# A change to a kernel

A Trainium2 kernel in raw Bass. Each change is traced through the code before it is run; then its result is given, and at the end why.

## The inputs

From the reference program:

~~~python
kernel_name = 'mk_dlrm_tower_d1_rec_r8_42e1bf'
~~~

The reference program's inputs, by name, type and shape:

~~~text
r_dense_t: float32 [2048, 256]
ids: int32 [2048, 26]
tbl_0: float32 [1250, 64]
tbl_1: float32 [12500, 64]
tbl_2: float32 [1000, 64]
tbl_3: float32 [1250, 64]
tbl_4: float32 [12500, 64]
tbl_5: float32 [1000, 64]
tbl_6: float32 [1000, 64]
tbl_7: float32 [125000, 64]
tbl_8: float32 [125000, 64]
tbl_9: float32 [12500, 64]
tbl_10: float32 [1250, 64]
tbl_11: float32 [125000, 64]
tbl_12: float32 [1250, 64]
tbl_13: float32 [12500, 64]
tbl_14: float32 [1000, 64]
tbl_15: float32 [1000, 64]
tbl_16: float32 [1250, 64]
tbl_17: float32 [12500, 64]
tbl_18: float32 [12500, 64]
tbl_19: float32 [1000, 64]
tbl_20: float32 [1250, 64]
tbl_21: float32 [1250, 64]
tbl_22: float32 [1000, 64]
tbl_23: float32 [1250, 64]
tbl_24: float32 [1000, 64]
tbl_25: float32 [1250, 64]
W_top1: float32 [768, 512]
b_top1: float32 [512]
W_top2: float32 [512, 256]
b_top2: float32 [256]
W_top3: float32 [256, 1]
L0_rec_Wd: float32 [128, 256]
L0_rec_gd: float32 [128]
L0_rec_bd: float32 [128]
L0_rec_Ws: float32 [128, 64]
L0_rec_gs: float32 [128]
L0_rec_bs: float32 [128]
L0_rec_Wsi: float32 [32, 26]
L0_rec_gsi: float32 [32]
L0_rec_bsi: float32 [32]
L0_rec_Wl: float32 [512, 528]
L0_rec_gl: float32 [512]
L0_rec_bl: float32 [512]
~~~

## The kernel

This version passes the check below. Parts that the changes do not touch are left out, as marked.

~~~python
import concourse.bass as bass
from concourse import mybir
from contextlib import ExitStack
F32 = mybir.dt.float32
I32 = mybir.dt.int32
ALU = mybir.AluOpType
ACT = mybir.ActivationFunctionType
AX = mybir.AxisListType
B, DENSE, NF, D, E, P = 2048, 256, 26, 64, 128, 32
MAXD, DIMS = 512, 384
H1, H2 = 512, 256
EPS = 1e-5
BLK = 128
NBLK = B // BLK
STEPS = 4
ROWS = 128
FULL = 4
# ... lines 18 to 20 left out
UNITS = REG // 2
COLS = 1 + UNITS * (FULL + 1)
SPS = 2 * COLS
# ... lines 24 to 26 left out
SQ = 4
TC = P + 2
NS = NBLK * STEPS
SIDE = 2 * P + 2
# ... lines 31 to 33 left out
KT = 5
KL = ZROWS - 128 * (KT - 1)
ZK = DIMS // 128
DK = DENSE // 128
DMA = 16
# ... lines 39 to 56 left out
def dlrm_kernel(nc, dense_t, ids, row_base, tables, ws_t, gs, bs, wsi_t, wd_t, gd, bd, wl_pairs,
                g_of_p, g_of_q, b_of_p, b_of_q, is_p, is_q, identity, gl, bl, w1, b1, w2, b2, w3, out):
    ctx = ExitStack()
    def sb(name, shape, dt=F32):
        return ctx.enter_context(nc.sbuf_tensor(name, shape, dt))
    def pb(name, shape):
        return ctx.enter_context(nc.psum_tensor(name, shape, F32))
    def sem(name):
        return ctx.enter_context(nc.semaphore(name))
    with ctx:
        ident = sb("ident", [128, 128])
        feature_id = sb("feature_id", [ROWS, NBLK * BGA], I32)
        rows = [sb(f"rows{k}", [ROWS, GATHERS[k]], I32) for k in range(STEPS)]
        base = sb("base", [ROWS, GA], I32)
        wc = sb("wc", [2 * D, E])
        wcg = sb("wcg", [2 * D, E])
        wc_e = sb("wc_e", [E, 2 * D])
        gram_w = sb("gram_w", [2 * D, 2 * D])
        NPROJ = FULL + 1 + STEPS * (1 + UNITS)
        proj = sb("proj", [ROWS, NPROJ, P])
        proj_mean = sb("proj_mean", [ROWS, NPROJ])
        gs_b = sb("gs_b", [2 * D, E])
        bs_b = sb("bs_b", [NF, E])
        y_bias = sb("y_bias", [E, P])
        wd = sb("wd", [128, DK, E])
        wd_mean = sb("wd_mean", [128, DK])
# ... lines 83 to 90 stand in the diff
        bp = sb("bp", [128, KT])
        bq = sb("bq", [128, KT])
        isp = sb("isp", [128, KT, P])
        isq = sb("isq", [128, KT, P])
        coef = sb("coef", [128, 4, KT])
        fold = sb("fold", [128, KT, SIDE])
        fold_q = sb("fold_q", [128, KT, P])
        w1_s = sb("w1_s", [128, ZK + DK, H1])
        gl_c = sb("gl_c", [128, ZK])
        bl_c = sb("bl_c", [128, ZK])
        b1_c = sb("b1_c", [128, H1 // 128])
        b1_f = sb("b1_f", [128, H1 // 128])
        w2_s = sb("w2_s", [128, H1 // 128, H2])
        b2_c = sb("b2_c", [128, H2 // 128])
        w3_s = sb("w3_s", [128, H2 // 128])
        emb = [sb(f"emb{k}", [ROWS, GATHERS[k], D]) for k in range(STEPS)]
        emb_t = [sb(f"emb_t{i}", [2 * D, GA // 2 * ROWS]) for i in range(2)]
        quad = sb("quad", [ROWS, GA, D])
        var = sb("var", [ROWS, GA])
        eps = sb("eps", [128, 1])
        std = sb("std", [ROWS, GA])
        rstd = sb("rstd", [ROWS, GA])
        emb_r = [sb(f"emb_r{i}", [ROWS, REG, D]) for i in range(2)]
        emb_s = sb("emb_s", [ROWS, 2, D])
        mix = [sb(f"mix{i}", [2 * D, COLS * P]) for i in range(2)]
        y = sb("y", [E, SPS, P])
        ysq = sb("ysq", [E, SPS, P])
        yvar = sb("yvar", [E, SPS])
        ystd = sb("ystd", [E, SPS])
        yrstd = sb("yrstd", [E, SPS])
# ... lines 121 to 130 stand in the diff
        zc = sb("zc", [BLK, ZROWS])
        zk = sb("zk", [128, KT, BLK])
        stats = sb("stats", [BLK, 6])
        mv = sb("mv", [BLK, 2])
        zstd = sb("zstd", [BLK, 1])
        zrstd = sb("zrstd", [BLK, 1])
        zshift = sb("zshift", [BLK, 1])
        z = sb("z", [BLK, DIMS])
# ... lines 139 to 145 stand in the diff
        ps_y = pb("ps_y", [128, 1024])
        ps_z = pb("ps_z", [128, 512])
        ps_a = pb("ps_a", [128, 512])
# ... lines 149 to 156 stand in the diff
        mlp_w_in = sem("mlp_w_in")
        dense_x_in = sem("dense_x_in")
        dense_h_in = sem("dense_h_in")
        gathered = [sem(f"gathered{k}") for k in range(STEPS)]
        out_done = sem("out_done")
        prep_dve = sem("prep_dve")
        prep_pe = sem("prep_pe")
        prep_act = sem("prep_act")
# ... lines 165 to 181 left out
        yrstd_ready = sem("yrstd_ready")
        v_ready = sem("v_ready")
        gram_psum = sem("gram_psum")
# ... lines 185 to 194 stand in the diff
        zt_ready = sem("zt_ready")
        zc_ready = sem("zc_ready")
        zk_psum = sem("zk_psum")
# ... lines 198 to 207 left out
        h1_psum = sem("h1_psum")
        h1_ready = sem("h1_ready")
        h2_psum = sem("h2_psum")
# ... lines 211 to 218 stand in the diff
                engine.wait_ge(semaphore, count)
        def blocks(engine, body):
            body(0, True, False)
            body(1, False, False)
            with engine.Fori(2, NBLK - 1) as b:
                body(b, False, False)
            body(NBLK - 1, False, True)
        block = ctx.enter_context(nc.Block())
        @block.sync
# ... lines 228 to 237 stand in the diff
            sp.dma_start(gl_c[:, :], gl).then_inc(mlp_w_in, DMA)
            sp.dma_start(bl_c[:, :], bl).then_inc(mlp_w_in, DMA)
            sp.dma_start(b1_c[:, :], b1).then_inc(mlp_w_in, DMA)
            sp.dma_start(b2_c[:, :], b2).then_inc(mlp_w_in, DMA)
            def dense_for_x(b):
                sp.wait_ge(x_psum, b)
                sp.dma_start(dense_x[:, :, :], dense_t[:, :, bass.ds(b * BLK, BLK)]).then_inc(dense_x_in, DMA)
            def body(b, first, last):
                if first:
                    dense_for_x(1)
                if not last:
# ... lines 249 to 265 stand in the diff
            def body(b, first, last):
                for k in range(STEPS):
                    n, at = GATHERS[k], sum(GATHERS[:k])
                    if not first:
                        pool.wait_ge(gathered[k], n * DMA * b)
                    pool.tensor_tensor(rows[k][:, :], feature_id[:, bass.ds(b * BGA + at, n)],
                                       base[:, 0:n], ALU.add).then_inc(rows_ready, 1)
                    if not first and k == 0:
                        pool.wait_ge(special_ready, b)
                    elif not first:
# ... lines 276 to 278 left out
                    for g in range(n):
                        pool.indirect_dma_start(
                            out=emb[k][:, g, :], out_offset=None, in_=tables,
                            in_offset=bass.IndirectOffsetOnAxis(ap=rows[k][:, g:g + 1], axis=0),
                        ).then_inc(gathered[k], DMA)
# ... lines 284 to 300 stand in the diff
                n = GATHERS[k] // 2 * ROWS
                nc.scalar.copy(emb_t[par][:, 0:n], ps_t[:, 0:n]).then_inc(emb_t_ready, 1)
            def copy_mix(s, par):
                act.wait_ge(mix_psum, s + 1)
                wait(act, y_psum, 2 * s - 2)
                nc.scalar.copy(mix[par][:, :], ps_m[:, :]).then_inc(mix_ready, 1)
            def std_emb(s, k):
                act.wait_ge(var_ready, s + 1)
                wait(act, rstd_ready, s)
                n = GATHERS[k]
                nc.scalar.activation(std[:, 0:n], var[:, 0:n], ACT.Sqrt, bias=eps[:, 0:1],
                                     scale=1.0 / E).then_inc(std_ready, 1)
            def std_y(s):
                act.wait_ge(yvar_ready, s + 1)
                wait(act, yrstd_ready, s)
# ... lines 316 to 324 stand in the diff
                nc.scalar.activation(zstd[:, :], mv[:, 1:2], ACT.Sqrt, bias=eps[:, 0:1]).then_inc(zstd_ready, 1)
            def square_y(s, h):
                act.wait_ge(y_ready, 2 * s + 1 + h)
                if h == 0:
                    wait(act, yvar_ready, s)
                c = slice(h * SPS // 2, (h + 1) * SPS // 2)
                nc.scalar.activation(ysq[:, c, :], y[:, c, :], ACT.Square).then_inc(ysq_ready, 1)
            def copy_gram(s, b, k):
                act.wait_ge(gram_psum, s + 1)
                if k == 0:
                    wait(act, zc_ready, b)
                src = ps_z[:, 0:SPS // SQ * TC].rearrange("p (g q) -> p q g", q=TC)
# ... lines 337 to 344 stand in the diff
                nc.scalar.copy(zk[:, 0:4, :], ps_a[:, :].rearrange("p (t s) -> p t s", t=4))
                nc.scalar.copy(zk[0:KL, KT - 1, :], ps_b[0:KL, 0:BLK]).then_inc(zk_ready, 1)
            def normalise_z(b):
                act.wait_ge(zshift_ready, b + 1)
                wait(act, z_t_psum, b)
                nc.scalar.activation(z[:, :], ps_a[:, 0:DIMS], ACT.Identity, bias=zshift[:, 0:1],
                                     scale=zrstd[:, 0:1]).then_inc(z_ready, 1)
            def copy_z_t(b):
                act.wait_ge(z_t_psum, b + 1)
                wait(act, h1_psum, b)
                nc.scalar.copy(z_t[:, :, :], ps_b[:, 0:DIMS].rearrange("p (t s) -> p t s", t=ZK)).then_inc(z_t_ready, 1)
            def relu_h1(b):
                act.wait_ge(h1_psum, b + 1)
                wait(act, h2_psum, b)
                for m in range(H1 // 128):
                    last = nc.scalar.activation(h1[:, m, :], ps_a[:, m * BLK:(m + 1) * BLK], ACT.Relu,
                                                bias=b1_f[:, m:m + 1])
# ... lines 362 to 367 stand in the diff
                                                bias=b2_c[:, m:m + 1])
# ... lines 369 to 396 stand in the diff
                            copy_emb_t(i + 3, (k + 3) % STEPS, (k + 1) % 2)
                        copy_mix(i + 1, (k + 1) % 2)
                        if not first:
                            copy_zk(b - 1)
                    if not (last and k >= 2):
                        std_emb(i + 2, (k + 2) % STEPS)
                    if k == 0:
                        if b2:
                            relu_h2(b - 2)
# ... lines 406 to 411 stand in the diff
                    if k != 3:
                        std_y(i)
                    if k != 1 and not (last and k == 3):
                        copy_mix(i + 1, (k + 1) % 2)
                    if k == 0:
                        if b2:
# ... lines 418 to 420 left out
                    if k == 2 and not first:
                        std_z(b - 1)
                    if k > 0:
                        copy_gram(i - 1, b, k - 1)
                    elif not first:
# ... lines 426 to 435 stand in the diff
            copy_gram(NS - 1, b, STEPS - 1)
            relu_h2(b - 1)
# ... lines 438 to 441 left out
            copy_z_t(b)
# ... lines 443 to 446 left out
        def _(dve):
            def quad_form(s, k):
                dve.wait_ge(q_psum, s + 1)
                wait(dve, var_ready, s)
                n = GATHERS[k]
                nc.vector.tensor_tensor(quad[:, 0:n, :], ps_q[:, 0:n * D].rearrange("r (g d) -> r g d", d=D),
                                        emb[k][:, :, :], ALU.mult).then_inc(quad_ready, 1)
            def sum_quad(s, k):
                wait(dve, std_ready, s)
                dve.wait_ge(quad_ready, s + 1)
                n = GATHERS[k]
                nc.vector.tensor_reduce(var[:, 0:n], quad[:, 0:n, :], AX.X, ALU.add).then_inc(var_ready, 1)
            def scale_emb(s, b, k, par):
# ... lines 460 to 464 left out
                wait(dve, mix_psum, s - 1)
                dve.wait_ge(rstd_ready, s + 1)
                nc.vector.tensor_tensor(emb_r[par][:, :, :], emb[k][:, 0:REG, :],
                                        rstd[:, 0:REG].unsqueeze(2).to_broadcast([ROWS, REG, D]),
                                        ALU.mult).then_inc(emb_r_ready, 1)
            def scale_special(b):
                dve.wait_ge(rstd_ready, 4 * b + 1)
                wait(dve, mix_psum, 4 * b)
                nc.vector.tensor_tensor(emb_s[:, :, :], emb[0][:, REG:GA, :],
                                        rstd[:, REG:GA].unsqueeze(2).to_broadcast([ROWS, GA - REG, D]),
                                        ALU.mult).then_inc(special_ready, 1)
            def bias_y(s, h):
                if h == 0:
                    wait(dve, v_ready, s)
# ... lines 479 to 481 left out
                nc.vector.tensor_tensor(y[:, h * n:(h + 1) * n, :], src,
                                        y_bias[:, :].unsqueeze(1).to_broadcast([E, n, P]),
                                        ALU.add).then_inc(y_ready, 1)
            def sum_squares(s):
                dve.wait_ge(ysq_ready, 2 * s + 2)
                nc.vector.tensor_reduce(yvar[:, :], ysq[:, :, :], AX.X, ALU.add).then_inc(yvar_ready, 1)
            def normalise_y(s, b, k, par):
                wait(dve, gram_psum, s - 1)
                dve.wait_ge(x_ready, b + 1)
                xk = x[:, :].rearrange("e (j k g) -> e k g j", j=SQ, k=STEPS)[:, k]
                nc.vector.tensor_copy(v[par][:, :, P].rearrange("e (g j) -> e g j", j=SQ), xk)
# ... lines 493 to 495 left out
                nc.vector.tensor_tensor(v[par][:, :, 0:P], y[:, :, :],
                                        yrstd[:, :].unsqueeze(2).to_broadcast([E, SPS, P]),
                                        ALU.mult).then_inc(v_ready, 1)
            def scale_x(b):
# ... lines 500 to 511 stand in the diff
                nc.vector.tensor_copy(zc[:, SIDE_END - 2:SIDE_END - 1], ps_sum).then_inc(sumx_ready, 1)
            def transpose_gram(b):
                dve.wait_ge(gram_ready, 4 * b + 4)
                wait(dve, zc_ready, b)
                nc.vector.transpose(zt[:, :], gram[:, 0:P, :].rearrange("p q g -> p (q g)")).then_inc(zt_ready, 1)
                wait(dve, zk_psum, b)
# ... lines 518 to 523 left out
            def stats_z(b):
                dve.wait_ge(z_psum, b + 1)
                nc.vector.bn_stats(stats[:, :], ps_a[:, :]).then_inc(stats_ready, 1)
# ... lines 527 to 529 left out
            def shift_z(b):
                dve.wait_ge(zstd_ready, b + 1)
                wait(dve, z_ready, b)
                nc.vector.reciprocal(zrstd[:, :], zstd[:, :]).then_inc(zrstd_ready, 1)
                dve.wait_ge(zrstd_ready, b + 1)
                nc.vector.tensor_scalar(zshift[:, :], zrstd[:, :], mv[:, 0:1], -1.0, ALU.mult,
                                        ALU.mult).then_inc(zshift_ready, 1)
            done = [0]
            def link(instruction):
                done[0] += 1
# ... lines 540 to 546 stand in the diff
            nc.vector.memset(zc[:, SIDE_END - 1:SIDE_END], 1.0)
            nc.vector.memset(v[0][:, :, P + 1], 1.0)
# ... lines 549 to 555 stand in the diff
            assert done[0] == DVE_WC
            link(nc.vector.tensor_tensor(wcg[:, :], wc[:, :], gs_b[:, :], ALU.mult))
            dve.wait_ge(prep_pe, PE_GRAM)
# ... lines 559 to 564 stand in the diff
                                         proj_mean[:, :].unsqueeze(2).to_broadcast([ROWS, NPROJ, P]), ALU.subtract))
            assert done[0] == DVE_PROJ
            dve.wait_ge(x_w_in, 3 * DMA)
            link(nc.vector.tensor_reduce(wd_mean[:, :], wd[:, :, :], AX.X, ALU.add))
            link(nc.vector.scalar_tensor_tensor(
                wd[:, :, :], wd_mean[:, :].unsqueeze(2).to_broadcast([128, DK, E]), -1.0 / E, wd[:, :, :],
                ALU.mult, ALU.add))
            assert done[0] == DVE_WD
            quad_form(0, 0)
# ... lines 574 to 585 stand in the diff
            def fold_norm_over_p():
                dve.wait_ge(wl_in, 7 * DMA)
                a = coef[:, :, :]
                nc.vector.tensor_tensor(a[:, 0], bq[:, :], gp[:, :], ALU.mult)
                nc.vector.tensor_tensor(a[:, 1], bp[:, :], gq[:, :], ALU.mult)
                nc.vector.tensor_tensor(a[:, 2], gp[:, :], gq[:, :], ALU.mult)
                link(nc.vector.tensor_tensor(a[:, 3], bp[:, :], bq[:, :], ALU.mult))
                link(nc.vector.tensor_tensor(fold_q[:, :, :], isq[:, :, :],
                                             a[:, 1].unsqueeze(2).to_broadcast([128, KT, P]), ALU.mult))
                link(nc.vector.tensor_tensor(fold[:, :, P:2 * P], isp[:, :, :],
                                             a[:, 0].unsqueeze(2).to_broadcast([128, KT, P]), ALU.mult))
                link(nc.vector.tensor_tensor(fold[:, :, P:2 * P], fold[:, :, P:2 * P], fold_q[:, :, :], ALU.add))
                nc.vector.tensor_scalar(fold[:, :, SIDE - 1], a[:, 3], float(E), None, ALU.mult)
                nc.vector.tensor_copy(fold[0:P, KT - 1, SIDE - 2:SIDE - 1], bp[0:P, KT - 1:KT])
                link(nc.vector.tensor_scalar(fold[0:P, KT - 1, 0:P], ident[0:P, 0:P], gp[0:P, KT - 1:KT], None, ALU.mult))
                assert done[0] == DVE_FOLD
            def fold_norm_over_z():
                dve.wait_ge(prep_pe, PE_B1)
                link(nc.vector.tensor_tensor(b1_f[:, :], ps_a[:, 0:H1 // 128], b1_c[:, :], ALU.add))
                assert done[0] == DVE_B1
                for kt in range(ZK - 1):
                    nc.vector.tensor_scalar(w1_s[:, kt, :], w1_s[:, kt, :], gl_c[:, kt:kt + 1], None, ALU.mult)
                link(nc.vector.tensor_scalar(w1_s[:, ZK - 1, :], w1_s[:, ZK - 1, :], gl_c[:, ZK - 1:ZK], None, ALU.mult))
                assert done[0] == DVE_W1
            def scale_wl():
                dve.wait_ge(prep_pe, PE_FOLD)
                link(nc.vector.tensor_tensor(wl[:, :, :], wl[:, :, :],
                                             coef[:, 2, :].unsqueeze(2).to_broadcast([128, KT, MAXD]), ALU.mult))
                assert done[0] == DVE_WL
            def body(b, first, last):
                b2 = not isinstance(b, int) or b >= 2
                for k in range(STEPS):
                    i = 4 * b + k
                    bias_y(i, 0)
                    bias_y(i, 1)
                    if not (last and k >= 2):
                        sum_quad(i + 2, (k + 2) % STEPS)
                    if k == 2:
                        copy_sumx(b)
# ... lines 625 to 630 stand in the diff
                    if k == 0 and not last:
                        scale_x(b + 1)
                    if k == 2 and not first:
                        shift_z(b - 1)
                    if k == 3 and not last:
# ... lines 636 to 651 stand in the diff
            shift_z(NBLK - 1)
        @block.tensor
        def _(pe):
            mm = nc.tensor.matmul
            def transpose_emb(s, b, k):
                pe.wait_ge(gathered[k], GATHERS[k] * DMA * (b + 1))
                wait(pe, emb_t_ready, s)
                for t in range(GATHERS[k] // 2):
                    last = nc.tensor.transpose(ps_t[:, t * ROWS:(t + 1) * ROWS],
                                               emb[k][:, 2 * t:2 * t + 2, :].rearrange("r g d -> r (g d)"),
                                               ident[:, :])
                last.then_inc(emb_t_psum, 1)
            def apply_gram_w(s, k, par):
                pe.wait_ge(emb_t_ready, s + 1)
                wait(pe, quad_ready, s)
# ... lines 667 to 670 left out
            def project(s, b, k, par):
                pe.wait_ge(emb_r_ready, s + 1)
                pe.wait_ge(special_ready, b + 1)
                wait(pe, mix_ready, s)
# ... lines 675 to 680 left out
                first = FULL + 1 + k * (1 + UNITS)
# ... lines 682 to 685 left out
            def expand(s, par):
                pe.wait_ge(mix_ready, s + 1)
                for h in range(2):
                    wait(pe, y_ready, 2 * s - 1 + h)
                    mm(ps_y[:, h * 512:(h + 1) * 512], wcg[h * D:(h + 1) * D, :], mix[par][h * D:(h + 1) * D, :],
                       start=True, stop=True).then_inc(y_psum, 1)
            def gram_v(s, par):
                pe.wait_ge(v_ready, s + 1)
                wait(pe, gram_ready, s)
                for g in range(SPS // SQ):
                    for j in range(SQ):
                        m = SQ * g + j
                        last = mm(ps_z[32 * j:32 * j + 32, g * TC:(g + 1) * TC], v[par][:, m, 0:P],
                                  v[par][:, m, :], start=True, stop=True)
                last.then_inc(gram_psum, 1)
            def project_x(b):
                pe.wait_ge(dense_x_in, DMA * (b + 1))
# ... lines 703 to 719 stand in the diff
                nc.tensor.transpose(ps_b[0:KL, 0:BLK], zc[:, 128 * (KT - 1):ZROWS], ident[:, :]).then_inc(zk_psum, 1)
            def z_first(b):
                pe.wait_ge(zk_ready, b + 1)
                for t in range(3):
                    mm(ps_a[:, :], zk[:, t, :], wl[:, t, :], start=(t == 0), stop=False)
            def z_second(b):
                for t in range(3, KT):
                    rows = 128 if t < KT - 1 else KL
                    last = mm(ps_a[:, :], zk[0:rows, t, :], wl[0:rows, t, :], start=False, stop=(t == KT - 1))
                last.then_inc(z_psum, 1)
            def transpose_z(b, x_blocks):
                pe.wait_ge(z_ready, b + 1)
                pe.wait_ge(sumx_ready, x_blocks)
                for t in range(ZK):
                    last = nc.tensor.transpose(ps_b[:, t * BLK:(t + 1) * BLK], z[:, t * 128:(t + 1) * 128], ident[:, :])
                last.then_inc(z_t_psum, 1)
            def top1(b, half):
                if half == 0:
                    pe.wait_ge(z_t_ready, b + 1)
                    pe.wait_ge(dense_h_in, DMA * (b + 1))
                for m in range(half * 2, half * 2 + 2):
                    for kt in range(ZK + DK):
                        rhs = z_t[:, kt, :] if kt < ZK else dense_h[:, kt - ZK, :]
                        last = mm(ps_a[:, m * BLK:(m + 1) * BLK], w1_s[:, kt, m * 128:(m + 1) * 128], rhs,
                                  start=(kt == 0), stop=(kt == ZK + DK - 1))
                if half == 1:
                    last.then_inc(h1_psum, 1)
            def top2(b):
                pe.wait_ge(h1_ready, b + 1)
                n = H1 // 128
                for m in range(H2 // 128):
                    for kt in range(n):
                        last = mm(ps_a[:, m * BLK:(m + 1) * BLK], w2_s[:, kt, m * 128:(m + 1) * 128], h1[:, kt, :],
                                  start=(kt == 0), stop=(kt == n - 1))
                last.then_inc(h2_psum, 1)
            def top3(b):
# ... lines 756 to 772 stand in the diff
            pe.wait_ge(prep_dve, DVE_WC)
            nc.tensor.transpose(ps_a[:, 0:2 * D], wc[:, :], ident[:, :]).then_inc(prep_pe, 1)
            pe.wait_ge(prep_act, ACT_WCE)
# ... lines 776 to 788 stand in the diff
            pe.wait_ge(prep_dve, DVE_YBIAS)
            def body(b, first, last):
                b2 = not isinstance(b, int) or b >= 2
                for k in range(STEPS):
                    i = 4 * b + k
                    expand(i, k % 2)
                    if k == 0:
                        if b2:
                            top2(b - 2)
                        if not last:
# ... lines 799 to 821 stand in the diff
                        if not first:
                            if isinstance(b, int) and b == 1:
                                pe.wait_ge(prep_dve, DVE_WL)
                                pe.wait_ge(prep_act, ACT_FOLD)
# ... lines 826 to 834 stand in the diff
            b = NBLK - 1
            gram_v(NS - 1, (NS - 1) % 2)
            top2(b - 1)
            top3(b - 1)
            transpose_z_pairs(b, NBLK)
            z_first(b)
            z_second(b)
            transpose_z(b, NBLK)
            top1(b, 0)
            top1(b, 1)
            top2(b)
            top3(b)
def kernel(**inputs):
    import numpy as np
# ... lines 849 to 854 left out
    wl = f("L0_rec_Wl")
    gsi, bsi = f("L0_rec_gsi"), f("L0_rec_bsi")
    wl_pairs = np.zeros((128, KT, MAXD), wl.dtype)
    of_p = np.zeros((128, KT), np.int64)
    of_q = np.zeros((128, KT), np.int64)
    is_p = np.zeros((128, KT, P), np.float32)
    is_q = np.zeros((128, KT, P), np.float32)
    b_of_p, b_of_q = np.zeros((2, 128, KT), bsi.dtype)
# ... lines 863 to 866 left out
        b_of_p[r, t], b_of_q[r, t] = bsi[p], bsi[q]
        is_p[r, t, p] = is_q[r, t, q] = 1.0
# ... lines 869 to 885 left out
    wsi_t = f("L0_rec_Wsi").T
    proj = np.zeros((ROWS, FULL + 1 + STEPS * (1 + UNITS), P), wsi_t.dtype)
    for k in range(STEPS):
        for h in range(2):
            first = SPS * k + COLS * h
# ... lines 891 to 906 left out
    w1 = f("W_top1")
    arrays = {
# ... lines 909 to 916 left out
        "wd_t": k_tiles(f("L0_rec_Wd").T),
# ... lines 918 to 921 left out
        "g_of_q": gsi[of_q],
        "b_of_p": b_of_p,
        "b_of_q": b_of_q,
        "is_p": is_p,
        "is_q": is_q,
        "identity": np.eye(128, dtype=np.float32),
        "gl": columns(f("L0_rec_gl")[:DIMS]),
        "bl": columns(f("L0_rec_bl")[:DIMS]),
        "w1": k_tiles(np.concatenate([w1[:DIMS], w1[MAXD:]], axis=0)),
        "b1": columns(f("b_top1")),
        "w2": k_tiles(f("W_top2")),
        "b2": columns(f("b_top2")),
        "w3": columns(f("W_top3").reshape(-1)),
    }
# ... lines 936 to 942 stand in the diff
~~~

## The check

Each version is built for the chip and then run in the instruction-level simulator with its race detector on. The run must end, and the outputs must be finite and agree with the reference within bounds. A version can fail by a data race, a semaphore race, a deadlock, NaN or inf, wrong values, a read of memory that it has not written, or a refusal by the build. The simulator fills memory that was never written with NaN and refuses most reads of bytes that still belong to an earlier tile.

## Change 1, to the kernel above

~~~diff
--- before.py
+++ after.py
@@ -83,8 +83,8 @@
         wc_mean = sb("wc_mean", [2 * D, 1])
         gd_c = sb("gd_c", [E, 1])
         bd_c = sb("bd_c", [E, 1])
-        mean_ones = sb("mean_ones", [E, E])
         ones = sb("ones", [E, 1])
+        table_warm = sb("table_warm", [128, 1])
         wl = sb("wl", [128, KT, MAXD])
         gp = sb("gp", [128, KT])
         gq = sb("gq", [128, KT])
@@ -121,10 +121,12 @@
         v = [sb(f"v{i}", [E, SPS, TC]) for i in range(2)]
         dense_x = sb("dense_x", [128, DK, BLK])
         dense_h = sb("dense_h", [128, DK, BLK])
-        xsq = sb("xsq", [E, BLK])
-        xstd = sb("xstd", [E, BLK])
-        xrstd = sb("xrstd", [E, BLK])
-        x_scaled = sb("x_scaled", [E, BLK])
+        xsq = sb("xsq", [BLK, E])
+        xvar = sb("xvar", [BLK, 1])
+        xstd = sb("xstd", [BLK, 1])
+        xrstd = sb("xrstd", [BLK, 1])
+        x_scaled = sb("x_scaled", [BLK, E])
+        x_next = sb("x_next", [E, BLK])
         x = sb("x", [E, BLK])
         gram = sb("gram", [128, TC, BLK // SQ])
         zt = sb("zt", [BLK, P * P])
@@ -139,7 +141,7 @@
         z_t = sb("z_t", [128, ZK, BLK])
         h1 = sb("h1", [128, H1 // 128, BLK])
         h2 = sb("h2", [128, H2 // 128, BLK])
-        score = sb("score", [1, BLK])
+        scores = sb("scores_sb", [BLK, NBLK])
         ps_t = pb("ps_t", [128, 512])
         ps_q = pb("ps_q", [128, 512])
         ps_m = pb("ps_m", [128, 512])
@@ -149,8 +151,10 @@
         ps_b = pb("ps_b", [128, 512])
         ps_sum = ps_b[:, 0:1]
         ps_x = ps_b[:, 384:512]
-        ps_xv = ps_b[:, 256:384]
+        ps_xt = ps_b[:, 256:384]
+        ps_score = ps_a[:, 256:257]
         ids_in = sem("ids_in")
+        ws_in = sem("ws_in")
         interaction_w_in = sem("interaction_w_in")
         x_w_in = sem("x_w_in")
         wl_in = sem("wl_in")
@@ -185,10 +189,11 @@
         gram_ready = sem("gram_ready")
         x_psum = sem("x_psum")
         xsq_ready = sem("xsq_ready")
-        xvar_psum = sem("xvar_psum")
         xstd_ready = sem("xstd_ready")
         xrstd_ready = sem("xrstd_ready")
         x_scaled_ready = sem("x_scaled_ready")
+        xt_psum = sem("xt_psum")
+        x_next_ready = sem("x_next_ready")
         x_ready = sem("x_ready")
         sumx_psum = sem("sumx_psum")
         sumx_ready = sem("sumx_ready")
@@ -211,8 +216,8 @@
         h2_ready = sem("h2_ready")
         score_psum = sem("score_psum")
         score_ready = sem("score_ready")
-        DVE_CONST, DVE_WC, DVE_GRAM, DVE_PROJ, DVE_WD, DVE_YBIAS, DVE_FOLD, DVE_B1, DVE_W1, DVE_WL = 1, 4, 6, 9, 11, 12, 17, 18, 19, 20
-        PE_WCE, PE_GRAM, PE_YBIAS, PE_B1, PE_FOLD = 1, 2, 3, 4, 5
+        DVE_CONST, DVE_WC, DVE_GRAM, DVE_PROJ, DVE_WD, DVE_YBIAS, DVE_FOLD, DVE_WL, DVE_B1, DVE_W1 = 1, 4, 6, 9, 11, 12, 17, 18, 19, 20
+        PE_WCE, PE_GRAM, PE_YBIAS, PE_FOLD, PE_B1 = 1, 2, 3, 4, 5
         ACT_WCE, ACT_FOLD = 1, 2
         def wait(engine, semaphore, count):
             if not isinstance(count, int) or count > 0:
@@ -228,10 +233,16 @@
         def _(sp):
             sp.dma_start(feature_id[:, :], ids).then_inc(ids_in, DMA)
             sp.dma_start(base[:, :], row_base).then_inc(ids_in, DMA)
+            sp.dma_start(proj[:, :, :], wsi_t).then_inc(interaction_w_in, DMA)
+            sp.dma_start(bs_b[:, :], bs.partition_broadcast(NF)).then_inc(interaction_w_in, DMA)
             sp.dma_start(dense_x[:, :, :], dense_t[:, :, 0:BLK]).then_inc(dense_x_in, DMA)
-            sp.dma_start(wd[:, :, :], wd_t).then_inc(x_w_in, DMA)
             sp.dma_start(gd_c[:, :], gd).then_inc(x_w_in, DMA)
             sp.dma_start(bd_c[:, :], bd).then_inc(x_w_in, DMA)
+            sp.dma_start(wl[:, :, :], wl_pairs).then_inc(wl_in, DMA)
+            for tile, source in ((gp, g_of_p), (gq, g_of_q), (bp, b_of_p), (bq, b_of_q)):
+                sp.dma_start(tile[:, :], source).then_inc(wl_in, DMA)
+            sp.dma_start(isp[:, :, :], is_p).then_inc(wl_in, DMA)
+            sp.dma_start(isq[:, :, :], is_q).then_inc(wl_in, DMA)
             sp.dma_start(w1_s[:, :, :], w1).then_inc(mlp_w_in, DMA)
             sp.dma_start(w2_s[:, :, :], w2).then_inc(mlp_w_in, DMA)
             sp.dma_start(w3_s[:, :], w3).then_inc(mlp_w_in, DMA)
@@ -249,17 +260,14 @@
                     dense_for_x(b + 2)
                 wait(sp, h1_psum, b)
                 sp.dma_start(dense_h[:, :, :], dense_t[:, :, bass.ds(b * BLK, BLK)]).then_inc(dense_h_in, DMA)
-                if not first:
-                    sp.wait_ge(score_ready, b)
-                    sp.dma_start(out[:, bass.ds((b - 1) * BLK, BLK)], score[:, :]).then_inc(out_done, DMA)
             body(0, True, False)
             with sp.Fori(1, NBLK - 2) as b:
                 body(b, False, False)
             body(NBLK - 2, False, True)
             body(NBLK - 1, False, True)
             sp.wait_ge(score_ready, NBLK)
-            sp.dma_start(out[:, (NBLK - 1) * BLK:B], score[:, :]).then_inc(out_done, DMA)
-            sp.wait_ge(out_done, DMA * NBLK)
+            sp.dma_start(out, scores[:, :]).then_inc(out_done, DMA)
+            sp.wait_ge(out_done, DMA)
         @block.gpsimd
         def _(pool):
             pool.wait_ge(ids_in, 2 * DMA)
@@ -284,17 +292,13 @@
             blocks(pool, body)
         @block.scalar
         def _(act):
-            act.dma_start(wc[0:D, :], ws_t).then_inc(interaction_w_in, DMA)
-            act.dma_start(wc[D:2 * D, :], ws_t).then_inc(interaction_w_in, DMA)
-            act.dma_start(ident[:, :], identity).then_inc(interaction_w_in, DMA)
-            act.dma_start(gs_b[:, :], gs.partition_broadcast(2 * D)).then_inc(interaction_w_in, DMA)
-            act.dma_start(bs_b[:, :], bs.partition_broadcast(NF)).then_inc(interaction_w_in, DMA)
-            act.dma_start(proj[:, :, :], wsi_t).then_inc(interaction_w_in, DMA)
-            act.dma_start(wl[:, :, :], wl_pairs).then_inc(wl_in, DMA)
-            for tile, source in ((gp, g_of_p), (gq, g_of_q), (bp, b_of_p), (bq, b_of_q)):
-                act.dma_start(tile[:, :], source).then_inc(wl_in, DMA)
-            act.dma_start(isp[:, :, :], is_p).then_inc(wl_in, DMA)
-            act.dma_start(isq[:, :, :], is_q).then_inc(wl_in, DMA)
+            act.dma_start(wc[0:D, :], ws_t).then_inc(ws_in, DMA)
+            act.dma_start(wc[D:2 * D, :], ws_t).then_inc(ws_in, DMA)
+            act.dma_start(ident[:, :], identity).then_inc(ws_in, DMA)
+            act.dma_start(gs_b[:, :], gs.partition_broadcast(2 * D)).then_inc(ws_in, DMA)
+            act.dma_start(wd[:, :, :], wd_t).then_inc(x_w_in, DMA)
+            act.wait_ge(prep_dve, DVE_CONST)
+            nc.scalar.activation(table_warm[:, :], eps[:, 0:1], ACT.Sqrt)
             def copy_emb_t(s, k, par):
                 act.wait_ge(emb_t_psum, s + 1)
                 wait(act, q_psum, s - 1)
@@ -316,9 +320,16 @@
                 nc.scalar.activation(ystd[:, :], yvar[:, :], ACT.Sqrt, bias=eps[:, 0:1],
                                      scale=1.0 / P).then_inc(ystd_ready, 1)
             def std_x(b):
-                act.wait_ge(xvar_psum, b + 1)
+                act.wait_ge(xsq_ready, b + 1)
                 wait(act, xrstd_ready, b)
-                nc.scalar.activation(xstd[:, :], ps_xv, ACT.Sqrt, bias=eps[:, 0:1]).then_inc(xstd_ready, 1)
+                nc.scalar.activation(xstd[:, :], xvar[:, :], ACT.Sqrt, bias=eps[:, 0:1],
+                                     scale=1.0 / E).then_inc(xstd_ready, 1)
+            def gain_x(b):
+                act.wait_ge(xt_psum, b + 1)
+                act.wait_ge(x_w_in, 3 * DMA)
+                wait(act, x_ready, b)
+                nc.scalar.activation(x_next[:, :], ps_xt, ACT.Identity, bias=bd_c[:, 0:1],
+                                     scale=gd_c[:, 0:1]).then_inc(x_next_ready, 1)
             def std_z(b):
                 act.wait_ge(mv_ready, b + 1)
                 wait(act, zrstd_ready, b)
@@ -337,8 +348,8 @@
                 nc.scalar.copy(gram[:, :, k * (SPS // SQ):(k + 1) * (SPS // SQ)], src).then_inc(gram_ready, 1)
             def square_x(b):
                 act.wait_ge(x_psum, b + 1)
-                wait(act, xvar_psum, b)
-                nc.scalar.activation(xsq[:, :], ps_x, ACT.Square).then_inc(xsq_ready, 1)
+                wait(act, xstd_ready, b)
+                nc.scalar.activation(xsq[:, :], ps_x, ACT.Square, accum_out=xvar[:, :]).then_inc(xsq_ready, 1)
             def copy_zk(b):
                 act.wait_ge(zk_psum, b + 1)
                 wait(act, z_psum, b)
@@ -362,6 +373,8 @@
                 last.then_inc(h1_ready, 1)
             def relu_h2(b):
                 act.wait_ge(h2_psum, b + 1)
+                if isinstance(b, int) and b == 0:
+                    act.wait_ge(mlp_w_in, 7 * DMA)
                 wait(act, score_psum, b)
                 for m in range(H2 // 128):
                     last = nc.scalar.activation(h2[:, m, :], ps_a[:, m * BLK:(m + 1) * BLK], ACT.Relu,
@@ -369,28 +382,27 @@
                 last.then_inc(h2_ready, 1)
             def copy_score(b):
                 act.wait_ge(score_psum, b + 1)
-                wait(act, out_done, DMA * b)
-                nc.scalar.copy(score[:, :], ps_a[0:1, 256:384]).then_inc(score_ready, 1)
+                nc.scalar.copy(scores[:, bass.ds(b, 1)], ps_score).then_inc(score_ready, 1)
             act.wait_ge(prep_pe, PE_WCE)
             nc.scalar.copy(wc_e[:, :], ps_a[:, 0:2 * D]).then_inc(prep_act, 1)
+            copy_emb_t(0, 0, 0)
             square_x(0)
-            copy_emb_t(0, 0, 0)
             copy_emb_t(1, 1, 1)
             std_emb(0, 0)
             std_x(0)
+            gain_x(0)
             copy_mix(0, 0)
             copy_emb_t(2, 2, 0)
             std_emb(1, 1)
-            act.wait_ge(mlp_w_in, 7 * DMA)
             def body(b, first, last):
                 b2 = not isinstance(b, int) or b >= 2
                 for k in range(STEPS):
                     i = 4 * b + k
                     if k == 0 and b2:
                         relu_h1(b - 2)
+                    if k == 1 and not last:
+                        gain_x(b + 1)
                     square_y(i, 0)
-                    if k == 3 and not first:
-                        copy_z_t(b - 1)
                     square_y(i, 1)
                     if k == 1:
                         if not last:
@@ -406,6 +418,8 @@
                         if not last:
                             square_x(b + 1)
                     if k == 3:
+                        if not first:
+                            copy_z_t(b - 1)
                         std_y(i)
                     if k != 1 and not (last and k >= 1):
                         copy_emb_t(i + 3, (k + 3) % STEPS, (k + 1) % 2)
@@ -426,10 +440,10 @@
                         copy_gram(i - 1, b - 1, STEPS - 1)
                     if k == 2 and not first:
                         normalise_z(b - 1)
-                if first:
-                    act.wait_ge(prep_pe, PE_FOLD)
-                    act.wait_ge(prep_dve, DVE_WL)
-                    nc.scalar.copy(wl[0:SIDE, KT - 1, :], ps_a[0:SIDE, :]).then_inc(prep_act, 1)
+                    if k == 2 and first:
+                        act.wait_ge(prep_pe, PE_FOLD)
+                        act.wait_ge(prep_dve, DVE_WL)
+                        nc.scalar.copy(wl[0:SIDE, KT - 1, :], ps_a[0:SIDE, :]).then_inc(prep_act, 1)
             blocks(act, body)
             b = NBLK - 1
             relu_h1(b - 1)
@@ -500,12 +514,13 @@
                 dve.wait_ge(xstd_ready, b + 1)
                 nc.vector.reciprocal(xrstd[:, :], xstd[:, :]).then_inc(xrstd_ready, 1)
                 dve.wait_ge(xrstd_ready, b + 1)
-                nc.vector.tensor_tensor(x_scaled[:, :], ps_x, xrstd[:, :], ALU.mult).then_inc(x_scaled_ready, 1)
+                wait(dve, xt_psum, b)
+                nc.vector.tensor_scalar(x_scaled[:, :], ps_x, xrstd[:, 0:1], None,
+                                        ALU.mult).then_inc(x_scaled_ready, 1)
             def finish_x(b):
-                dve.wait_ge(x_scaled_ready, b + 1)
+                dve.wait_ge(x_next_ready, b + 1)
                 wait(dve, sumx_psum, b)
-                nc.vector.tensor_scalar(x[:, :], x_scaled[:, :], gd_c[:, 0:1], bd_c[:, 0:1],
-                                        ALU.mult, ALU.add).then_inc(x_ready, 1)
+                nc.vector.tensor_copy(x[:, :], x_next[:, :]).then_inc(x_ready, 1)
             def copy_sumx(b):
                 dve.wait_ge(sumx_psum, b + 1)
                 wait(dve, zk_psum, b)
@@ -540,7 +555,6 @@
                 instruction.then_inc(prep_dve, 1)
                 dve.wait_ge(prep_dve, done[0])
             nc.vector.memset(gram_w[:, :], 0.0)
-            nc.vector.memset(mean_ones[:, :], 1.0 / E)
             nc.vector.memset(ones[:, :], 1.0)
             nc.vector.memset(eps[:, :], EPS)
             nc.vector.memset(zc[:, SIDE_AT - 1:SIDE_AT], 0.0)
@@ -549,7 +563,7 @@
             nc.vector.memset(v[1][:, :, P + 1], 1.0)
             link(nc.vector.memset(fold[:, :, :], 0.0))
             assert done[0] == DVE_CONST
-            dve.wait_ge(interaction_w_in, 6 * DMA)
+            dve.wait_ge(ws_in, 4 * DMA)
             link(nc.vector.tensor_reduce(wc_mean[:, :], wc[:, :], AX.X, ALU.add))
             link(nc.vector.tensor_scalar(wc_mean[:, :], wc_mean[:, :], 1.0 / E, None, ALU.mult))
             link(nc.vector.tensor_scalar(wc[:, :], wc[:, :], wc_mean[:, 0:1], None, ALU.subtract))
@@ -559,6 +573,7 @@
             nc.vector.tensor_copy(gram_w[0:D, 0:D], ps_a[0:D, 0:D])
             link(nc.vector.tensor_copy(gram_w[D:2 * D, D:2 * D], ps_a[D:2 * D, D:2 * D]))
             assert done[0] == DVE_GRAM
+            dve.wait_ge(interaction_w_in, 2 * DMA)
             link(nc.vector.tensor_reduce(proj_mean[:, :], proj[:, :, :], AX.X, ALU.add))
             link(nc.vector.tensor_scalar(proj_mean[:, :], proj_mean[:, :], 1.0 / P, None, ALU.mult))
             link(nc.vector.tensor_tensor(proj[:, :, :], proj[:, :, :],
@@ -574,12 +589,12 @@
             sum_quad(0, 0)
             scale_emb(0, 0, 0, 0)
             scale_special(0)
+            scale_x(0)
             quad_form(1, 1)
             sum_quad(1, 1)
             dve.wait_ge(prep_pe, PE_YBIAS)
             link(nc.vector.tensor_copy(y_bias[:, :], ps_y[:, 0:P]))
             assert done[0] == DVE_YBIAS
-            scale_x(0)
             finish_x(0)
             scale_emb(1, 0, 1, 1)
             quad_form(2, 2)
@@ -625,6 +640,8 @@
                     sum_squares(i)
                     if not (last and k >= 2):
                         scale_emb(i + 2, b + (k + 2) // STEPS, (k + 2) % STEPS, k % 2)
+                    if k == 2 and not last:
+                        scale_special(b + 1)
                     if k == 2 and not first:
                         stats_z(b - 1)
                     normalise_y(i, b, k, k % 2)
@@ -636,16 +653,14 @@
                         finish_x(b + 1)
                     if not (last and k >= 1):
                         quad_form(i + 3, (k + 3) % STEPS)
-                    if k == 2 and not last:
-                        scale_special(b + 1)
                     if k == 0 and not first:
                         transpose_gram(b - 1)
                     if k == 0 and first:
                         fold_norm_over_p()
-                    if k == 1 and first:
-                        fold_norm_over_z()
                     if k == 2 and first:
                         scale_wl()
+                    if k == 0 and isinstance(b, int) and b == 1:
+                        fold_norm_over_z()
             blocks(dve, body)
             transpose_gram(NBLK - 1)
             stats_z(NBLK - 1)
@@ -703,17 +718,17 @@
                 wait(pe, x_scaled_ready, b)
                 wait(pe, z_t_ready, b - 2)
                 for kt in range(DK):
-                    last = mm(ps_x, wd[:, kt, :], dense_x[:, kt, :], start=(kt == 0), stop=(kt == DK - 1))
+                    last = mm(ps_x, dense_x[:, kt, :], wd[:, kt, :], start=(kt == 0), stop=(kt == DK - 1))
                 last.then_inc(x_psum, 1)
-            def variance_x(b):
-                pe.wait_ge(xsq_ready, b + 1)
-                mm(ps_xv, mean_ones[:, :], xsq[:, :], start=True, stop=True).then_inc(xvar_psum, 1)
+            def transpose_x(b):
+                pe.wait_ge(x_scaled_ready, b + 1)
+                nc.tensor.transpose(ps_xt, x_scaled[:, :], ident[:, :]).then_inc(xt_psum, 1)
             def sum_x(b):
                 pe.wait_ge(x_ready, b + 1)
                 mm(ps_sum, x[:, :], ones[:, :], start=True, stop=True).then_inc(sumx_psum, 1)
             def transpose_z_pairs(b, x_blocks):
                 pe.wait_ge(zc_ready, b + 1)
-                pe.wait_ge(x_scaled_ready, x_blocks)
+                pe.wait_ge(x_next_ready, x_blocks)
                 wait(pe, score_ready, b)
                 for t in range(KT - 1):
                     nc.tensor.transpose(ps_a[:, t * BLK:(t + 1) * BLK], zc[:, t * 128:(t + 1) * 128], ident[:, :])
@@ -756,17 +771,18 @@
                 pe.wait_ge(h2_ready, b + 1)
                 n = H2 // 128
                 for kt in range(n):
-                    last = mm(ps_a[0:1, 256:384], w3_s[:, kt:kt + 1], h2[:, kt, :], start=(kt == 0), stop=(kt == n - 1))
+                    last = mm(ps_score, h2[:, kt, :], w3_s[:, kt:kt + 1], start=(kt == 0), stop=(kt == n - 1))
                 last.then_inc(score_psum, 1)
             def bias_from_bl():
                 pe.wait_ge(mlp_w_in, 7 * DMA)
+                pe.wait_ge(prep_act, ACT_FOLD)
                 for m in range(H1 // 128):
                     for kt in range(ZK):
                         last = mm(ps_a[:, m:m + 1], w1_s[:, kt, m * 128:(m + 1) * 128], bl_c[:, kt:kt + 1],
                                   start=(kt == 0), stop=(kt == ZK - 1))
                 last.then_inc(prep_pe, 1)
             def fold_wl():
-                pe.wait_ge(prep_dve, DVE_B1)
+                pe.wait_ge(prep_dve, DVE_FOLD)
                 for t in range(KT):
                     last = mm(ps_a[0:SIDE, :], fold[:, t, :], wl[:, t, :], start=(t == 0), stop=(t == KT - 1))
                 last.then_inc(prep_pe, 1)
@@ -776,13 +792,13 @@
             mm(ps_a[:, 0:2 * D], wc_e[:, :], wc_e[:, :], start=True, stop=True).then_inc(prep_pe, 1)
             pe.wait_ge(prep_dve, DVE_PROJ)
             mm(ps_y[:, 0:P], bs_b[:, :], proj[0:NF, 0, :], start=True, stop=True).then_inc(prep_pe, 1)
+            transpose_emb(0, 0, 0)
             pe.wait_ge(prep_dve, DVE_WD)
             project_x(0)
-            transpose_emb(0, 0, 0)
             apply_gram_w(0, 0, 0)
             transpose_emb(1, 0, 1)
-            variance_x(0)
             apply_gram_w(1, 1, 1)
+            transpose_x(0)
             project(0, 0, 0, 0)
             transpose_emb(2, 0, 2)
             apply_gram_w(2, 2, 0)
@@ -799,23 +815,24 @@
                             project_x(b + 1)
                     if k == 2 and not first:
                         z_second(b - 1)
-                    if k == 3 and not first:
-                        transpose_z(b - 1, b + 1)
+                    if k == 1 and not last:
+                        transpose_x(b + 1)
                     if not (last and k >= 1):
                         transpose_emb(i + 3, b + (k + 3) // STEPS, (k + 3) % STEPS)
                     if not (last and k == 3):
                         project(i + 1, b + (k + 1) // STEPS, (k + 1) % STEPS, (k + 1) % 2)
-                    if k == 0:
-                        if b2:
-                            top3(b - 2)
-                        if not last:
-                            variance_x(b + 1)
+                    if k == 0 and b2:
+                        top3(b - 2)
                     if k == 1 and not first:
                         transpose_z_pairs(b - 1, NBLK if last else b + 2)
                     if k == 3 and not first:
-                        top1(b - 1, 0)
+                        transpose_z(b - 1, b + 1)
                     if not (first and k == 0):
                         gram_v(i - 1, (k + 1) % 2)
+                    if k == 3 and not first:
+                        if isinstance(b, int) and b == 1:
+                            pe.wait_ge(prep_dve, DVE_W1)
+                        top1(b - 1, 0)
                     if not (last and k >= 1):
                         apply_gram_w(i + 3, (k + 3) % STEPS, (k + 1) % 2)
                     if k == 1:
@@ -826,9 +843,9 @@
                             z_first(b - 1)
                         sum_x(b)
                     if k == 1 and first:
+                        fold_wl()
+                    if k == 3 and first:
                         bias_from_bl()
-                    if k == 2 and first:
-                        fold_wl()
                     if k == 3 and not first:
                         top1(b - 1, 1)
             blocks(pe, body)
@@ -936,7 +953,7 @@
     nc = bacc.Bacc("TRN2", target_bir_lowering=False, num_devices=1)
     args = [nc.dram_tensor(f"in_{name}", a.shape, mybir.dt.from_np(a.dtype), kind="ExternalInput").ap()
             for name, a in arrays.items()]
-    out = nc.dram_tensor("scores", (1, B), F32, kind="ExternalOutput").ap()
+    out = nc.dram_tensor("scores", (BLK, NBLK), F32, kind="ExternalOutput").ap()
     dlrm_kernel(nc, *args, out)
     r = run_bass_kernel_spmd(nc, [{f"in_{name}": a for name, a in arrays.items()}], core_ids=[0])
-    return np.moveaxis(r.results[0]["scores"].reshape(NBLK, SQ, STEPS, SPS // SQ), 1, -1).reshape(B, 1)
+    return np.moveaxis(r.results[0]["scores"].T.reshape(NBLK, SQ, STEPS, SPS // SQ), 1, -1).reshape(B, 1)
~~~

### Trace

1. The diff, hunk by hunk.
 - Buffers: `mean_ones` goes and `table_warm` comes. `xsq`, `xstd`, `xrstd`, `x_scaled` become row-major, `xvar` and `x_next` are new, and `score` becomes `scores` [128,16].
 - PSUM: `ps_xt` takes columns 256:384 of `ps_b`; `ps_score` is `ps_a[:, 256:257]`.
 - Semaphores: `ws_in`, `xt_psum`, `x_next_ready` are new and `xvar_psum` goes. The `prep_dve` tail becomes FOLD 17, WL 18, B1 19, W1 20; `prep_pe` has FOLD 4, B1 5.
 - SP and ACT: loads are moved, and one output DMA is issued at the end.
 - ACT: a warm-up Sqrt, `gain_x`, `accum_out` in `square_x`, and moved `copy_z_t`, `copy_score`, `mlp_w_in` wait and `wl` copy.
 - DVE: `scale_x`, `finish_x`, the prologue order, an earlier `scale_special`, and `fold_norm_over_z` moved to block 1, k=0.
 - PE: `project_x` with swapped operands, `transpose_x`, a swapped `top3`, and moved `fold_wl`, `bias_from_bl`, `top1` and `transpose_z`.
 - Host: output shape and a `.T`.

2. Load counts. `ws_in` receives wc twice, ident and gs_b: 64, matching `dve.wait_ge(ws_in, 4 * DMA)`. `interaction_w_in` gets proj and bs_b: 32, awaited before `proj_mean`. `x_w_in` gets gd, bd, wd: 48, awaited by DVE and by `gain_x`. `wl_in` gets wl, four vectors, isp, isq: 112 = 7*16. PE's first use of ident follows DVE_WC, which follows `ws_in`. All agree.

3. Warm-up. `eps` is written by a DVE memset before the linked memset that makes `prep_dve` 1, and ACT waits for DVE_CONST. `table_warm` has no reader. Closed.

4. The x chain. `project_x` yields [sample, E] in `ps_x`; `square_x` sums squares per row into `xvar`; Sqrt uses 1/E and eps; DVE multiplies `ps_x` by `xrstd[:, 0:1]`; PE transposes to [E, sample]; ACT applies gain and bias per partition. The mathematics match. Can `transpose_x(1)` overwrite `ps_xt` before `gain_x(0)` has read it? `scale_x(1)` follows `finish_x(0)` on DVE, which waited for `x_next_ready` 1. It cannot.

5. Bank `ps_b`, block 0, k=1. Does `sum_x(0)` (column 0) collide with `gain_x(1)` reading 256:384? Before `sum_x(0)`, PE runs `apply_gram_w(4)`, which waits for `emb_t_ready` 5, the increment of `copy_emb_t(4)`, issued on ACT after `gain_x(1)`. ACT is strict FIFO per the Trainium skill's PSUM page, so this closes. In block 0, k=0, `project_x(1)` follows `expand(0)`, which needs `copy_mix(0)`, after `gain_x(0)`. Also closed.

6. Prologue for deadlock. PE: transpose_emb(0), project_x(0), apply_gram_w(0), transpose_emb(1), apply_gram_w(1), transpose_x(0). ACT: copy_emb_t(0), square_x(0), copy_emb_t(1), std_emb(0), std_x(0), gain_x(0). DVE: quad_form(0), sum_quad, scale_emb, scale_special, scale_x(0), quad_form(1). Each wait is met by an earlier item in another list; `apply_gram_w(1)` needs only `quad_ready` 1. No cycle.

7. `scale_special(b+1)` moved before `normalise_y` at k=2. It needs `mix_psum` 4b+4, from `project(4b+3)`, which precedes `gram_v` in PE's k=2 and needs `emb_r_ready` 4b+4 from DVE's k=1. No cycle.

8. The fold chain in block 0. DVE k=0 reaches 17; PE k=1 `fold_wl` writes `ps_a[0:SIDE, :]` and makes `prep_pe` 4; DVE k=2 `scale_wl` makes `prep_dve` 18; ACT at the end of k=2 waits for both, copies `ps_a` into `wl` and makes `prep_act` 2; PE k=3 `bias_from_bl` waits for that, writes `ps_a[:, 0:4]`, and makes `prep_pe` 5. The chain is ordered up to here.

9. Who reads `ps_a[:, 0:4]`, and what keeps PE off it? DVE block 1, k=0 ends with `transpose_gram(b - 1)` and then `fold_norm_over_z()`, which reads `ps_a[:, 0:H1 // 128]` and makes `prep_dve` 19. PE's next write to `ps_a` is `transpose_z_pairs(0, 3)` at block 1, k=1. Its own waits are `zc_ready` 1, `x_next_ready` 3, and `score_ready` 0, which is skipped.

10. Does `zc_ready` 1 imply the read? The printed `transpose_gram` ends in left-out lines; `zc` is filled there after `zt`, so its increment belongs to that call, which DVE issues before `fold_norm_over_z`. It says nothing of the later read. Does `x_next_ready` 3? It comes from `gain_x(2)` on `xt_psum` 3, on `x_scaled_ready` 3, from `scale_x(2)`, earlier still in DVE's k=0.

11. Could an earlier wait on PE order it? In block 1, k=1: `expand(5)` needs `y_ready` 9 and 10 (`bias_y(4)`) and `mix_ready` 6; `transpose_emb(8)` needs `emb_t_ready` 8; `project(6)` needs `emb_r_ready` 7 (`scale_emb(6)`, DVE k=0) and `special_ready` 2. ACT's inputs to these come from DVE's k=0 before `transpose_gram`. None lies after the read. The `prep_dve` waits, `DVE_WL` (18) and `DVE_W1` (20), come after `transpose_z_pairs`: the first directly before `z_first`, the second at k=3. The old `fold_wl` waited for DVE_B1; that wait now reads DVE_FOLD.

12. Result on the machine: DVE signals `zc_ready`, PE is released and writes `ps_a` columns 0:512 on all partitions, while DVE reads columns 0:4 of the same bank. Per the Trainium skill's PSUM page, a TensorE write and a VectorE read of one bank and quadrant must be kept apart by semaphores.

13. Remaining places. `relu_h2(0)`: in the Fori, b is no integer, so the `mlp_w_in` wait is not emitted, yet `h2_psum` follows PE's own wait for 7*DMA. `w1_s` scaling follows PE_B1, and `top1` waits for W1. `top3` gives [sample,1] in `ps_score`; `scores` columns and the host `.T` agree.

14. Forecast: the x chain and loads look sound. The unordered pair in steps 9 to 12 holds on every schedule, since no semaphore path joins the accesses, and appears at block 1 before any output is compared. A data race on `ps_a` is expected.

Verdict before the run: it fails with a data race (chance of passing: 8 in 100).

### Result

The version failed with a data race.

~~~text
PsumBankConflict: PSUM bank conflict (core 0): PE WRITE(ps_a) and the earlier DVE READ(ps_a) both use PSUM bank 6, partitions 0-31, and nothing orders them: the earlier instruction is DVE instruction #109 and engine PE is only synchronized with DVE instructions through #108.
Prior Instruction I-1297 : DVE TensorTensor wait:S[prep_pe]>=5 out=[dt.float32@b1_f_set:[[4, 128], [1, 4]]] in=[dt.float32@ps_a_set:[[512, 128], [1, 4]], dt.float32@b1_c_set:[[4, 128], [1, 4]]] op=AluOpType.add  update:S[prep_dve]++1
Current Instruction I-2066 :  PE Matmult wait:S[x_next_ready]>=3 out=[dt.float32@ps_a_set:[[512, 128], [1, 128]]] in=[dt.float32@ident_set:[[128, 128], [1, 128]], dt.float32@zc_set:[[587, 128], [1, 128]]] start_tensor_calc=True stop_tensor_calc=True is_transpose=True tile_size=(128, 128) tile_position=(0, 0) 
~~~

## Trying a fix

Steps 9 to 12 found it: DVE #109 is the `b1_f` add reading `ps_a`, and the Matmult waiting `x_next_ready` 3 is `transpose_z_pairs(0, 3)`. PE knows DVE only through #108. PE needs `DVE_B1` before that call; the later `DVE_W1` wait is too late.

~~~diff
--- before.py
+++ after.py
@@ -825,4 +825,6 @@
                         top3(b - 2)
                     if k == 1 and not first:
+                        if isinstance(b, int) and b == 1:
+                            pe.wait_ge(prep_dve, DVE_B1)
                         transpose_z_pairs(b - 1, NBLK if last else b + 2)
                     if k == 3 and not first:
~~~

Count 19 is raised by the DVE add itself, so its read of `ps_a` ends before PE transposes into the bank. DVE reaches the add at block 1, k=0, after `prep_pe` 5 from block 0, so no cycle is expected. The increment to 20 follows 19 through `link`. What remains is a second fault in later blocks or left-out lines; the `ps_b` orderings appear closed. Chance of passing: 88 in 100.

The patched version passed the check.

The run confirms that the added `DVE_B1` wait closes the reported pair and that no other race stops the patched version in the simulator; it was not run on a chip. The patch cures the fault and keeps the change. PE gives up starting `transpose_z_pairs(0, 3)` before the `b1_f` add ends. Calling `fold_norm_over_z()` before `transpose_gram(b - 1)` would likely also do, though that rests on left-out lines.

## Why change 1 failed

The rule that decides the case is that a TensorE write and a VectorE read of one PSUM bank and quadrant need semaphore order; it comes from the message and the Trainium skill's PSUM page. Before the change the read ran in block 0, and the `DVE_B1` wait at the head of `fold_wl` put every later PE write to `ps_a` after it. By that page, accesses that overlap on a chip raise PSUM_COLLISION, and the read mostly returns wrong data. A transpose that lands before the read also gives wrong `b1_f` values. The version was not run on a chip.

The trace in hindsight. Steps 9 to 12 decided it, and they hold. Step 1 wrongly counts `copy_score` among the moved parts: the diff changes its body and moves no call of it. Two clauses of step 6 are false: `apply_gram_w(1)` does not need only `quad_ready` 1, since its first line also waits for `emb_t_ready` 2, which `copy_emb_t(1)` gives; and not each wait is met from another list, since `sum_quad(0, 0)` waits for `quad_ready` 1, which DVE's own `quad_form(0, 0)` raises. None of these affects the verdict. Step 10 rested on left-out lines for the place of the `zc_ready` increment; the message supports it. The first run does not confirm all of steps 2 to 8 and 13, since it stopped at this conflict. The patched version adds one wait and leaves the x chain, the loads and the fold chain as change 1 has them, so its pass supports the outcome of those steps, in the simulator only; it does not prove each argument in them.

To carry over. When a PSUM read is moved or the wait that guarded it is retargeted, find the next access, read or write, by each other engine to that bank and quadrant. Check that a wait on that engine, at the access or before it, can be met only after the read has ended, directly or through other engines.
